# Two attention layers with dense blocks over eight 512-token sequences

A Trainium2 kernel in raw Bass, and a series of changes to it. Each change is traced through the code, then its result is given.

The kernel runs in phases that share eight PSUM banks; each phase opens its own semaphores and adds `BASE` to every one of them. In `attention_phase` each of the 128 heads is cut into four tiles of 128 queries, eight heads to a loop trip, with the last trip peeled off as a tail. TensorE writes a tile's scores into one of four `score` banks and the values to be patched in into `other`; VectorE merges them, adds the band in layer 0 and takes the negated row maximum. The Scalar engine takes the exponential and copies out the transposed probabilities, which TensorE then multiplies with the values, four heads to a group. Counting semaphores such as `score_mm`, `fixed`, `maxed`, `exped`, `turned` and `copied` order the engines, and the `_AHEAD` constants set how far each stage runs in front.

## The inputs

The reference program's inputs, by name, type and shape:

~~~text
L0_attn_x: float32 [8, 512, 128]
L0_attn_Wq: float32 [128, 128]
L0_attn_bq: float32 [128]
L0_attn_Wk: float32 [128, 128]
L0_attn_bk: float32 [128]
L0_attn_Wv: float32 [128, 128]
L0_attn_bv: float32 [128]
L0_attn_Wo: float32 [128, 128]
L0_attn_bo: float32 [128]
L0_attn_Wpk: float32 [128, 128]
L0_attn_bpk: float32 [128]
L0_attn_Wpq: float32 [128, 128]
L0_attn_bpq: float32 [128]
L0_attn_rel_emb: float32 [128, 128]
L0_ffn_W_r: float32 [128, 128]
L0_ffn_W_k: float32 [128, 128]
L0_ffn_W_v: float32 [128, 128]
L0_ffn_mu_r: float32 [128]
L0_ffn_mu_k: float32 [128]
L1_attn_Wq: float32 [128, 128]
L1_attn_Wk: float32 [128, 128]
L1_attn_Wv: float32 [128, 128]
L1_attn_u: float32 [16, 8]
L1_attn_v: float32 [16, 8]
L1_attn_Wo: float32 [128, 128]
L1_attn_bo: float32 [128]
L1_ffn_w1_w: float32 [512, 128]
L1_ffn_w1_s: float32 [512]
L1_ffn_w2_w: float32 [512, 128]
L1_ffn_w2_s: float32 [512]
L1_ffn_h1_w: float32 [512, 512]
L1_ffn_h1_s: float32 [512]
L1_ffn_h2_w: float32 [512, 512]
L1_ffn_h2_s: float32 [512]
L1_ffn_w3_w: float32 [128, 512]
L1_ffn_w3_s: float32 [128]
~~~

## The kernel

This version passes the check below. Parts that the changes do not touch are left out, as marked.

~~~python
from contextlib import ExitStack
import concourse.bass as bass
from concourse import mybir
F32 = mybir.dt.float32
BF16 = mybir.dt.bfloat16
U32 = mybir.dt.uint32
ALU = mybir.AluOpType
ACT = mybir.ActivationFunctionType
AX = mybir.AxisListType
B, T, C = 8, 512, 128
H = 16
DH = C // H
NT = T // 128
NHEAD = B * H
SPAN = 64
REL = 2 * SPAN
HID = 512
KH = HID // 128
EPS = 1e-5
Q_PART = [0, 0, 0, 1, 1, 2]
K_PART = [0, 1, 2, 0, 1, 0]
NTERM = len(Q_PART)
SR = NTERM * DH
R0 = SR + 3
R1 = 2 * SR
KHI, KLO, QLO, QHI = range(4)
GROUP = 4
NG = NHEAD // GROUP
UNROLL = 8
SCORE_AHEAD, EXP_AHEAD = 6, 5
CORR_AHEAD, KEY_AHEAD, LOAD_AHEAD = 4, 6, 7
PITCH_A = SPAN + T + SPAN
PITCH_B = 3 * REL
WIN = 2 * REL
VC = DH + 1
VW = 32
BASE = 32
SCALE = {0: (3 * DH) ** -0.5, 1: DH ** -0.5}
def build(nc, t):
    top = ExitStack()
    with top:
        sems, held = {}, ExitStack()
        def sem(name):
            if name not in sems:
                sems[name] = held.enter_context(nc.semaphore(name))
            return sems[name]
        def start_phase():
            with nc.Block() as block:
                @block.sync
                def _(sp):
                    for handle in sems.values():
                        sp.sem_inc(handle, BASE)
        def end_phase():
            with nc.Block() as block:
                @block.sync
                def _(sp):
                    for handle in sems.values():
                        sp.sem_clear(handle)
            held.close()
            sems.clear()
        bank = [top.enter_context(nc.psum_tensor(f"bank{i}", [128, 512], F32)) for i in range(8)]
        def dram(name, shape, dt):
            return nc.dram_tensor(name, shape, dt, kind="Internal").ap()
# ... lines 64 to 70 left out
        def tables_phase():
            with ExitStack() as ctx:
                def sb(name, shape, dt=F32):
                    return ctx.enter_context(nc.sbuf_tensor(name, shape, dt))
# ... lines 75 to 93 left out
                with nc.Block() as block:
                    @block.sync
                    def _(sp):
# ... lines 97 to 112 left out
                        for i in range(3):
                            sp.dma_start(table[:, SR + i, 0:REL], kparts[i][:, 0:REL]).then_inc(s_out, 16)
                            sp.dma_start(table[:, SR + i, REL:2 * REL], zeros[0:H, 0:REL]).then_inc(s_out, 16)
                        for b in range(B):
                            own = slice(b * H, b * H + H)
                            sp.dma_start(stack[0][own, SR:R0, KLO, :], ones[:, :]).then_inc(s_out, 16)
                            sp.dma_start(stack[0][own, SR:R0, KHI, :], ones[:, :]).then_inc(s_out, 16)
                            sp.dma_start(stack[0][own, SR:R0, QLO, :], zeros[0:SR, :]).then_inc(s_out, 16)
                            for i in range(3):
                                sp.dma_start(stack[0][own, SR + i, QHI, :], kparts[i][:, REL:REL + T]).then_inc(s_out, 16)
                        n_out = 4 * (2 + 2 * NT) + 2 * NTERM + 6 + 6 * B
                        sp.wait_ge(s_out, BASE + 16 * n_out)
                    @block.tensor
                    def _(pe):
                        pe.wait_ge(s_in, BASE + 16 * 8)
                        pe.matmul(bank[0][:, 0:REL], wpk[:, :], relt[:, :], start=True, stop=True).then_inc(s_ps, 1)
                        pe.matmul(bank[1][:, 0:REL], wpq[:, :], relt[:, :], start=True, stop=True).then_inc(s_ps, 1)
                        pe.wait_ge(s_e, BASE + 4)
                        pe.matmul(bank[2][0:H, 0:REL + 1], negblock[:, :], e[:, :], start=True, stop=True).then_inc(s_kps, 1)
                    @block.scalar
                    def _(act):
                        act.wait_ge(s_in, BASE + 16 * 8)
                        nc.scalar.activation(sc[:, 0:1], cols[:, 0:1], ACT.Identity, scale=SCALE[0]).then_inc(s_col, 1)
                        nc.scalar.activation(sc[:, 1:2], cols[:, 3:4], ACT.Identity, scale=SCALE[0]).then_inc(s_col, 1)
                        act.wait_ge(s_ps, BASE + 2)
                        nc.scalar.activation(pk[:, :], bank[0][:, 0:REL], ACT.Identity, bias=cols[:, 2:3]).then_inc(s_pk, 1)
                        act.wait_ge(s_col, BASE + 2)
                        nc.scalar.activation(pq[:, :], bank[1][:, 0:REL], ACT.Identity, bias=sc[:, 1:2], scale=SCALE[0]).then_inc(s_pk, 1)
                    @block.vector
                    def _(v):
# ... lines 143 to 146 left out
                        v.wait_ge(s_pk, BASE + 2)
                        v.tensor_tensor(bias[:, QLO:QLO + 1], sc[:, 0:1], pq[:, 0:1], ALU.add).then_inc(s_d, 1)
                        v.tensor_tensor(bias[:, QHI:QHI + 1], sc[:, 0:1], pq[:, last:REL], ALU.add).then_inc(s_d, 1)
                        v.tensor_tensor(bias[:, KLO:KLO + 1], cols[:, 1:2], pk[:, 0:1], ALU.add).then_inc(s_d, 1)
                        v.tensor_tensor(bias[:, KHI:KHI + 1], cols[:, 1:2], pk[:, last:REL], ALU.add).then_inc(s_d, 1)
                        v.tensor_scalar(d[:, 0, :], pq[:, :], pq[:, 0:1], None, ALU.subtract).then_inc(s_d, 1)
# ... lines 153 to 189 left out
                with nc.Block() as block:
                    @block.sync
                    def _(sp):
# ... lines 193 to 195 left out
                        with sp.Fori(0, B) as b:
# ... lines 197 to 204 left out
                            for j in range(NTERM):
                                rows = slice(DH * j, DH * j + DH)
                                sp.dma_start(stack[0][own, rows, KHI:KLO + 1, :], part[K_PART[j]][:, KHI:KLO + 1, :]).then_inc(p_out, 16)
                                sp.dma_start(stack[0][own, rows, QLO:QHI + 1, :], part[Q_PART[j]][:, QLO:QHI + 1, :]).then_inc(p_out, 16)
                            sp.wait_ge(p_v, BASE + b + 1)
                            sp.sem_inc(held_off, 1)
# ... lines 211 to 214 left out
                    def _(pe):
                        pe.wait_ge(w_in, BASE + 16 * 4)
                        with pe.Fori(0, B) as b:
                            pe.wait_ge(x_in, BASE + 16 * b + 16)
                            pe.wait_ge(p_full, BASE + b)
                            pe.wait_ge(p_v, BASE + b)
                            pe.matmul(bank[0][:, :], wq[:, :], xt[:, :], start=True, stop=True).then_inc(p_ps, 1)
                            pe.matmul(bank[1][:, :], wk[:, :], xt[:, :], start=True, stop=True).then_inc(p_ps, 1)
                            for n in range(NT):
                                last = pe.matmul(bank[2][:, n * 128:(n + 1) * 128], xt[:, n * 128:(n + 1) * 128], wv[:, :],
                                                 start=True, stop=True)
                            last.then_inc(v_ps, 1)
                    @block.scalar
                    def _(act):
                        with act.Fori(0, B) as b:
                            act.wait_ge(p_ps, BASE + 2 * b + 2)
                            act.wait_ge(p_lo, BASE + b)
                            for arr, src, scale in ((QLO, 0, SCALE[0]), (QHI, 0, SCALE[0]), (KLO, 1, 1.0), (KHI, 1, 1.0)):
                                last = nc.scalar.activation(full[:, arr, :], bank[src][:, :], ACT.Identity,
                                                            bias=bias[:, arr:arr + 1], scale=scale)
                            last.then_inc(p_full, 1)
                            act.wait_ge(p_full, BASE + b + 1)
                            act.wait_ge(p_out, BASE + 16 * n_out * b)
                            nc.scalar.copy(part[0][:, :, :], full[:, :, :]).then_inc(p_hi, 1)
# ... lines 239 to 257 left out
        def attention_phase(layer):
            rel = layer == 0
            with ExitStack() as ctx:
                def sb(name, shape, dt=F32):
                    return ctx.enter_context(nc.sbuf_tensor(f"a{layer}_{name}", shape, dt))
                def s(name):
                    return sem(f"a{layer}_{name}")
                rows = R0 if rel else R1
                stk = [sb(f"stk{i}", [rows, 4, T], BF16) for i in range(UNROLL)]
                vs = sb("vs", [128, GROUP * NT * VC + VW - VC])
                prob = [sb(f"prob{i}", [128, NT, T]) for i in range(2)]
                probt = [sb(f"probt{i}", [128, NT, T]) for i in range(GROUP)]
                negmax = [sb(f"negmax{i}", [128, NT]) for i in range(2)]
                ident = sb("ident", [128, 128])
                mask = sb("mask", [128, 128], U32)
                outs = sb("outs", [128, T])
                if rel:
                    tab = [sb(f"tab{i}", [R0, 2 * REL], BF16) for i in range(UNROLL)]
                    keyside = [sb(f"keyside{i}", [128, T]) for i in range(2)]
                    sheared = [sb(f"sheared{i}", [128, T]) for i in range(4)]
                    corr = [sb(f"corr{i}", [128, NT, REL]) for i in range(2)]
                    band = [sb(f"band{i}", [128, NT, WIN]) for i in range(2)]
                score = bank[0:4]
                rbank, tbank, cbank = bank[5:8]
                other = bank[4:5] if rel else bank[4:6]
                s_const, s_pad, held_off = s("const"), s("pad"), s("held_off")
                stk_in = [s(f"stk_in{i}") for i in range(UNROLL)]
                v_in = s("v_in")
                score_mm, fixed, mid_fixed, added, maxed, exped = (s(n) for n in ("score_mm", "fixed", "mid_fixed", "added", "maxed", "exped"))
                turned, copied, pv_mm, out_copied, out_written = (s(n) for n in ("turned", "copied", "pv_mm", "out_copied", "out_written"))
                if rel:
                    key_mm, key_copied, a_written, corr_mm, corr_copied, b_written = (
                        s(n) for n in ("key_mm", "key_copied", "a_written", "corr_mm", "corr_copied", "b_written"))
                    sheared_in = [s(f"sheared_in{i}") for i in range(4)]
                    band_in = [s(f"band_in{i}") for i in range(2)]
                poskey_in = s("poskey_in")
                class Head:
                    def __init__(self, i, at):
                        self.i, self.slot = i + at // UNROLL, at % UNROLL
                        self.n = UNROLL * i + at
                    def use(self, ring):
                        return (UNROLL // ring) * self.i + self.slot // ring
                def cut(n):
                    return min(T, 128 * n + (REL + SPAN if rel else 128))
                def fix_cols(n):
                    a = 128 * n + (SPAN if rel else 0)
                    return a, min(T, a + 128)
                def mid_cols(n):
                    return 128 * n + 1, min(T, 128 * n + 129)
                def win_cols(n):
                    a, e = 128 * n - SPAN, 128 * n - SPAN + WIN
                    return max(a, 0), min(e, T), max(a, 0) - a
                def hold(q, event, value):
                    q.wait_ge(event, BASE + value)
                    q.sem_inc(held_off, 1)
                per_stk = 32
                def head_load(sp, h):
                    j = h.slot
                    if rel:
                        sp.dma_start(stk[j][:, :, :], stack[0][h.n]).then_inc(stk_in[j], 16)
                        sp.dma_start(tab[j][:, :], table[h.n % H]).then_inc(stk_in[j], 16)
                    else:
                        sp.dma_start(stk[j][0:SR, KLO:QHI + 1, :], stack[1][h.n, 0:SR]).then_inc(stk_in[j], 16)
                        sp.dma_start(stk[j][SR:R1, QLO:QHI + 1, :], stack[1][h.n, SR:R1, 1:3, :]).then_inc(stk_in[j], 16)
                def shear_a_write(sp, h):
                    hold(sp, key_copied, h.n + 1)
                    sp.dma_start(shear_a[h.slot % 4, :, SPAN:SPAN + T], keyside[h.slot % 2][:, :]).then_inc(a_written, 16)
                def shear_a_read(sp, h):
                    hold(sp, a_written, 16 * (h.n + 1))
                    skew = bass.AP(shear_a.tensor, (h.slot % 4) * 128 * PITCH_A, [[PITCH_A + 1, 128], [1, T]])
                    sp.dma_start(sheared[h.slot % 4][:, :], skew).then_inc(sheared_in[h.slot % 4], 16)
                def shear_b_write(sp, h):
                    hold(sp, corr_copied, h.n + 1)
                    dst = shear_b[h.slot % 4].rearrange("(n p) c -> p n c", p=128)[:, :, REL:2 * REL]
                    sp.dma_start(dst, corr[h.slot % 2][:, :, :]).then_inc(b_written, 16)
                def shear_b_read(sp, h):
                    hold(sp, b_written, 16 * (h.n + 1))
                    skew = bass.AP(shear_b.tensor, (h.slot % 4) * T * PITCH_B + REL,
                                   [[PITCH_B - 1, 128], [128 * PITCH_B, NT], [1, WIN]])
                    sp.dma_start(band[h.slot % 2][:, :, :], skew).then_inc(band_in[h.slot % 2], 16)
                def sync_step(sp, i, j, left):
                    n = UNROLL * i + j
                    if rel and left > CORR_AHEAD:
                        shear_a_write(sp, Head(i, j + CORR_AHEAD + 1))
                    if rel and left > 1:
                        hold(sp, added, 4 * (n + 1))
                        shear_b_read(sp, Head(i, j + 2))
                    if rel and left > 2:
                        shear_b_write(sp, Head(i, j + 3))
                    if left > LOAD_AHEAD - 1:
                        hold(sp, maxed, 4 * n)
                        head_load(sp, Head(i, j + LOAD_AHEAD))
                    if rel and left > CORR_AHEAD:
                        shear_a_read(sp, Head(i, j + CORR_AHEAD + 1))
                start_phase()
                with nc.Block() as block:
                    @block.sync
                    def _(sp):
                        if rel:
                            head_load(sp, Head(0, 0))
                        sp.dma_start(vs[:, 0:GROUP * NT * VC], values[0]).then_inc(v_in, 16)
                        sp.dma_start(ident[:, :], t["ident"]).then_inc(s_const, 16)
                        sp.dma_start(mask[:, :], t[f"mask{layer}"]).then_inc(s_const, 16)
                        if not rel:
                            for i in range(UNROLL):
                                for j in range(NTERM):
                                    sp.dma_start(stk[i][SR + DH * j:SR + DH * j + DH, KLO, :],
                                                 t["poskey"][K_PART[j]]).then_inc(poskey_in, 16)
                        for j in range(1 if rel else 0, LOAD_AHEAD):
                            head_load(sp, Head(0, j))
                        if rel:
                            for j in range(4):
                                shear_a_write(sp, Head(0, j))
# ... lines 371 to 381 left out
                        for j in range(UNROLL):
                            sync_step(sp, NHEAD // UNROLL - 1, j, UNROLL - 1 - j)
                        sp.wait_ge(out_written, BASE + 16 * NG)
                    def score_tile(pe, h, n):
                        tile, k = 4 * h.n + n, stk[h.slot]
                        q = slice(128 * n, 128 * n + 128)
                        c = cut(n)
                        if n == 0:
                            pe.wait_ge(stk_in[h.slot], BASE + per_stk * (h.i + 1))
                        pe.wait_ge(exped, BASE + tile - 3)
                        lo = SR if rel else R1
                        pe.matmul(score[n][:, 0:c], k[0:lo, QLO, q], k[0:lo, KLO, 0:c], start=True, stop=True)
                        khi = KHI if rel else KLO
                        if c < T:
                            pe.matmul(score[n][:, c:T], k[:, QHI, q], k[:, khi, c:T], start=True, stop=True)
                        oth = other[n % len(other)]
                        pe.wait_ge(fixed if rel else mid_fixed, BASE + tile + 1 - len(other))
                        a, e = fix_cols(n)
                        last = pe.matmul(oth[:, 0:e - a], k[:, QHI, q], k[:, khi, a:e], start=True, stop=True)
                        if not rel:
                            a, e = mid_cols(n)
                            last = pe.matmul(oth[:, 128:128 + e - a], k[0:SR, QLO, q], k[0:SR, KLO, a:e],
                                             start=True, stop=True)
                        last.then_inc(score_mm, 1)
                    def turn(pe, h, k):
                        if k == 0:
                            pe.wait_ge(exped, BASE + 4 * h.n + 4)
                        pe.wait_ge(copied, BASE + 4 * h.n + k)
                        for n in range(NT):
                            last = pe.transpose(tbank[:, n * 128:(n + 1) * 128], prob[h.slot % 2][:, n, k * 128:(k + 1) * 128], ident[:, :])
                        last.then_inc(turned, 1)
                    def weigh(pe, h, k):
                        if k == 0:
                            pe.wait_ge(v_in, BASE + 16 * (h.use(GROUP) + 1))
                            pe.wait_ge(out_copied, BASE + h.use(GROUP))
                        pe.wait_ge(copied, BASE + 4 * h.n + k + 1)
                        for j in range(GROUP):
                            at = VC * (NT * j + k)
                            pe.matmul(cbank[32 * j:32 * j + VW, :], vs[:, at:at + VW], probt[j][:, k, :],
                                      start=(k == 0), stop=(k == NT - 1)).then_inc(pv_mm, 1)
                    def key_side(pe, h, corrs):
                        pe.wait_ge(stk_in[h.slot], BASE + per_stk * (h.i + 1))
                        pe.wait_ge(key_copied, BASE + h.n)
                        pe.wait_ge(corr_copied, BASE + corrs)
                        pe.matmul(rbank[:, :], tab[h.slot][:, 0:REL], stk[h.slot][:, KLO, :], start=True, stop=True).then_inc(key_mm, 1)
                    def correction(pe, h, keys):
                        pe.wait_ge(sheared_in[h.slot % 4], BASE + 16 * (h.use(4) + 1))
                        pe.wait_ge(key_copied, BASE + keys)
                        pe.wait_ge(corr_copied, BASE + h.n)
                        for n in range(NT):
                            q = slice(128 * n, 128 * n + 128)
                            pe.matmul(rbank[:, q], sheared[h.slot % 4][:, q], ident[:, :], start=True, stop=False)
                            last = pe.matmul(rbank[:, q], stk[h.slot][0:SR, QLO, q], tab[h.slot][0:SR, REL:2 * REL], start=False, stop=True)
                        last.then_inc(corr_mm, 1)
                    def ahead(i, j, k, tiles):
                        return Head(i, j + (k + tiles) // NT), (k + tiles) % NT
                    def tensor_step(pe, i, j, left):
                        own = Head(i, j)
                        for k in range(NT):
                            if left >= (k + SCORE_AHEAD) // NT:
                                score_tile(pe, *ahead(i, j, k, SCORE_AHEAD))
                            turn(pe, own, k)
                            if k and j % GROUP == GROUP - 1:
                                weigh(pe, own, k - 1)
                            if rel and k == 1 and left >= KEY_AHEAD:
                                key_side(pe, Head(i, j + KEY_AHEAD), own.n + CORR_AHEAD)
                        if rel and left >= CORR_AHEAD:
                            keys = own.n + KEY_AHEAD + 1 if left >= KEY_AHEAD else NHEAD
                            correction(pe, Head(i, j + CORR_AHEAD), keys)
                        if j % GROUP == GROUP - 1:
                            weigh(pe, own, NT - 1)
                    @block.tensor
                    def _(pe):
                        pe.wait_ge(s_const, BASE + 32)
                        if not rel:
                            pe.wait_ge(poskey_in, BASE + 16 * UNROLL * NTERM)
                        if rel:
                            for j in range(KEY_AHEAD):
                                key_side(pe, Head(0, j), 0)
                            for j in range(CORR_AHEAD):
                                correction(pe, Head(0, j), KEY_AHEAD)
                        for n in range(SCORE_AHEAD):
                            score_tile(pe, *ahead(0, 0, 0, n))
                        pe.wait_ge(s_pad, BASE + 1)
                        with pe.Fori(0, NHEAD // UNROLL - 1) as i:
                            for j in range(UNROLL):
                                tensor_step(pe, i, j, NHEAD)
                        for j in range(UNROLL):
                            tensor_step(pe, NHEAD // UNROLL - 1, j, UNROLL - 1 - j)
                    def mix(v, h, n):
                        v.wait_ge(score_mm, BASE + 4 * h.n + n + 1)
                        a, e = fix_cols(n)
                        v.sem_inc(held_off, 1)
                        v.copy_predicated(score[n][:, a:e], mask[:, 0:e - a], other[n % len(other)][:, 0:e - a]).then_inc(fixed, 1)
                    def finish(v, h, n):
                        v.wait_ge(fixed, BASE + 4 * h.n + n + 1)
                        if rel:
                            if n == 0:
                                v.wait_ge(band_in[h.slot % 2], BASE + 16 * (h.use(2) + 1))
                            a, e, w = win_cols(n)
                            v.tensor_tensor(score[n][:, a:e], score[n][:, a:e], band[h.slot % 2][:, n, w:w + e - a], ALU.add).then_inc(added, 1)
                        else:
                            a, e = mid_cols(n)
                            v.sem_inc(held_off, 1)
                            v.copy_predicated(score[n][:, a:e], ident[:, 0:e - a].bitcast(U32),
                                              other[n % len(other)][:, 128:128 + e - a]).then_inc(mid_fixed, 1)
                    def row_max(v, h, n):
                        v.wait_ge(added if rel else mid_fixed, BASE + 4 * h.n + n + 1)
                        if n == 0:
                            v.wait_ge(exped, BASE + 4 * (h.n - 1))
                        v.tensor_reduce(negmax[h.slot % 2][:, n:n + 1], score[n][:, :], AX.X, ALU.max, negate=True).then_inc(maxed, 1)
                    def key_out(v, h):
                        v.wait_ge(key_mm, BASE + h.n + 1)
                        v.wait_ge(a_written, BASE + 16 * (h.n - 1))
                        v.tensor_copy(keyside[h.slot % 2][:, :], rbank[:, :]).then_inc(key_copied, 1)
                    @block.vector
                    def _(v):
                        v.memset(vs[:, GROUP * NT * VC:], 0.0).then_inc(s_pad, 1)
                        v.wait_ge(s_const, BASE + 32)
                        if rel:
                            for j in range(KEY_AHEAD):
                                key_out(v, Head(0, j))
                        for n in range(SCORE_AHEAD):
                            mix(v, *ahead(0, 0, 0, n))
                            if n:
                                row_max(v, *ahead(0, 0, 0, n - 1))
                            finish(v, *ahead(0, 0, 0, n))
                        def vector_step(i, j, left):
                            for k in range(NT):
                                if left >= (k + SCORE_AHEAD) // NT:
                                    mix(v, *ahead(i, j, k, SCORE_AHEAD))
                                if left >= (k + SCORE_AHEAD - 1) // NT:
                                    row_max(v, *ahead(i, j, k, SCORE_AHEAD - 1))
                                if left >= (k + SCORE_AHEAD) // NT:
                                    finish(v, *ahead(i, j, k, SCORE_AHEAD))
                                if rel and k == 1 and left >= KEY_AHEAD:
                                    key_out(v, Head(i, j + KEY_AHEAD))
                        with v.Fori(0, NHEAD // UNROLL - 1) as i:
                            for j in range(UNROLL):
                                vector_step(i, j, NHEAD)
                        for j in range(UNROLL):
                            vector_step(NHEAD // UNROLL - 1, j, UNROLL - 1 - j)
                    def exp_tile(act, h, n):
                        act.wait_ge(maxed, BASE + 4 * h.n + n + 1)
                        if n == 0:
                            act.wait_ge(turned, BASE + 4 * (h.n - 1))
                        nc.scalar.activation(prob[h.slot % 2][:, n, :], score[n][:, :], ACT.Exp,
                                             bias=negmax[h.slot % 2][:, n:n + 1]).then_inc(exped, 1)
                    def copy_turned(act, h, k):
                        act.wait_ge(turned, BASE + 4 * h.n + k + 1)
                        act.wait_ge(pv_mm, BASE + 16 * h.use(GROUP))
                        nc.scalar.copy(probt[h.slot % GROUP][:, k, :], tbank[:, :]).then_inc(copied, 1)
                    def corr_out(act, h):
                        act.wait_ge(corr_mm, BASE + h.n + 1)
                        act.wait_ge(b_written, BASE + 16 * (h.n - 1))
                        nc.scalar.copy(corr[h.slot % 2][:, :, :], rbank[:, :].rearrange("p (n r) -> p n r", n=NT)).then_inc(corr_copied, 1)
                    @block.scalar
                    def _(act):
                        if rel:
                            for j in range(CORR_AHEAD):
                                corr_out(act, Head(0, j))
                        for n in range(EXP_AHEAD):
                            exp_tile(act, *ahead(0, 0, 0, n))
                        def scalar_step(i, j, left):
                            own = Head(i, j)
                            for k in range(NT):
                                copy_turned(act, own, k)
                                if left >= (k + EXP_AHEAD) // NT:
                                    exp_tile(act, *ahead(i, j, k, EXP_AHEAD))
                            if rel and left >= CORR_AHEAD:
                                corr_out(act, Head(i, j + CORR_AHEAD))
                            if j % GROUP == GROUP - 1:
                                g = own.use(GROUP)
                                hold(act, pv_mm, 16 * (g + 1))
                                if left:
                                    act.dma_start(vs[:, 0:GROUP * NT * VC], values[g + 1]).then_inc(v_in, 16)
                                act.wait_ge(out_written, BASE + 16 * g)
                                nc.scalar.copy(outs[:, :], cbank[:, :]).then_inc(out_copied, 1)
                                hold(act, out_copied, g + 1)
                                act.dma_start(heads_out[bass.ts(g, GROUP)], outs[:, :]).then_inc(out_written, 16)
                        with act.Fori(0, NHEAD // UNROLL - 1) as i:
                            for j in range(UNROLL):
                                scalar_step(i, j, NHEAD)
                        for j in range(UNROLL):
                            scalar_step(NHEAD // UNROLL - 1, j, UNROLL - 1 - j)
        def dense_phase(layer):
            first = layer == 0
            with ExitStack() as ctx:
                def sb(name, shape, dt=F32):
                    return ctx.enter_context(nc.sbuf_tensor(f"d{layer}_{name}", shape, dt))
                def s(name):
                    return sem(f"d{layer}_{name}")
                loads = []
                def const(name, shape, src, dt=F32):
                    tile = sb(name, shape, dt)
                    loads.append((tile, src))
                    return tile
                ident = const("ident", [128, 128], t["ident"])
                wo = const("wo", [C, C], t["WoT"] if first else t["Wo"])
                bo = const("bo", [128, C], (t["bo"] if first else t["bo1"]).partition_broadcast(128))
                if first:
                    w_r, w_k, w_v = (const(n, [C, C], t[n]) for n in ("W_rT", "W_kT", "W_vT"))
# ... lines 584 to 636 left out
                def norm_pool(p, b, i):
                    p.wait_ge(e[f"mv{i}"], BASE + b + 1)
                    p.sem_inc(held_off, 1)
                    p.tensor_scalar(veps[:, :], mv[:, :, 1], EPS, None, ALU.add).then_inc(e[f"ve{i}"], 1)
                    p.wait_ge(e[f"ve{i}"], BASE + b + 1)
                    p.tensor_tensor(rstd[:, :], veps[:, :], half[:, :], ALU.pow).then_inc(e[f"rs{i}"], 1)
                def flip(pe, dst, src, event):
                    for n in range(NT):
                        last = pe.transpose(dst[:, n * 128:(n + 1) * 128], src[:, n, :], ident[:, :])
                    last.then_inc(event, 1)
                def by_token(pe, dst, src, w, event):
                    for n in range(NT):
                        last = pe.matmul(dst[:, n * 128:(n + 1) * 128], src[:, n * 128:(n + 1) * 128], w, start=True, stop=True)
                    last.then_inc(event, 1)
# ... lines 651 to 653 left out
                with nc.Block() as block:
# ... lines 655 to 693 left out
                    def _(pe):
                        pe.wait_ge(c_in, BASE + 16 * len(loads))
                        with pe.Fori(0, B) as b:
                            pe.wait_ge(e["normed"], BASE + b + 1)
# ... lines 698 to 703 left out
                            if first:
                                flip(pe, bank[1], x1, e["tr1"])
                                pe.wait_ge(e["mixed"], BASE + b + 1)
                                pe.matmul(bank[2][:, :], w_k[:, :], xk[:, :], start=True, stop=True).then_inc(e["k_mm"], 1)
                                pe.wait_ge(e["vt"], BASE + b)
                                by_token(pe, bank[3], xr, w_r[:, :], e["r_mm"])
# ... lines 710 to 715 left out
                                pe.matmul(bank[0][:, :], wq[:, :], xt2[:, :], start=True, stop=True)
                                pe.matmul(bank[1][:, :], wqs[:, :], xt2[:, :], start=True, stop=True).then_inc(e["qk_mm"], 1)
                                by_token(pe, bank[3], xt2, wv[:, :], e["v_mm"])
                            else:
                                flip(pe, bank[7], x1, e["tr1"])
                                pe.wait_ge(e["xt1"], BASE + b + 1)
                                for m in range(KH):
                                    col = slice(128 * m, 128 * m + 128)
                                    pe.matmul(bank[m][:, :], w1[:, col], xt1[:, 1:1 + T], start=True, stop=True).then_inc(e["w1_mm"], 1)
                                    pe.matmul(bank[4 + m][:, :], w2[:, col], xt1[:, 1:1 + T], start=True, stop=True).then_inc(e["w2_mm"], 1)
                                pe.wait_ge(e["ha"], BASE + KH * b + KH)
                                for m in range(KH):
# ... lines 728 to 744 left out
                    def _(p):
                        p.memset(half[:, :], -0.5).then_inc(ready, 1)
                        p.wait_ge(ready, BASE + 1)
                        with p.Fori(0, B) as b:
                            norm_pool(p, b, 1)
                            norm_pool(p, b, 2)
                            if first:
                                p.wait_ge(e["qk"], BASE + b + 1)
                                p.tensor_tensor(rot[:, 1, :], qv[:, 1, :], trig[:, 1, :], ALU.mult)
                                p.tensor_tensor(rot[:, 3, :], qv[:, 1, :], trig[:, 3, :], ALU.mult).then_inc(e["r1"], 1)
                    @block.scalar
                    def _(act):
                        act.wait_ge(c_in, BASE + 16 * len(loads))
                        if first:
                            nc.scalar.activation(uvs[:, :], uv[:, :], ACT.Identity, scale=SCALE[1]).then_inc(uvs_in, 1)
                            act.wait_ge(uvs_in, BASE + 1)
                        with act.Fori(0, B) as b:
                            act.wait_ge(e["tr1"], BASE + b + 1)
                            nc.scalar.copy(xt1[:, 1:1 + T], bank[1 if first else 7][:, :]).then_inc(e["xt1"], 1)
                            if first:
                                act.wait_ge(e["r_mm"], BASE + b + 1)
# ... lines 766 to 792 left out
                    def _(v):
                        if first:
# ... lines 795 to 798 left out
                            v.wait_ge(fill, BASE + 5)
                        v.wait_ge(c_in, BASE + 16 * len(loads))
                        with v.Fori(0, B) as b:
                            v.wait_ge(e["head_in"], BASE + 32 * b + 32)
# ... lines 803 to 839 left out
                            v.wait_ge(e["gated"], BASE + b + 1)
                            v.tensor_tensor(pre[:, :, :], drop[:, :, :], x1[:, :, :], ALU.add).then_inc(e["added"], 1)
                            v.wait_ge(e["added"], BASE + b + 1)
                            v.wait_ge(e["f_stored"], BASE + 16 * b)
                            norm_vector(v, b, pre, x2, 2)
# ... lines 845 to 875 left out
def _tables(np):
# ... lines 877 to 892 left out
    return {
        "ident": np.eye(128, dtype=np.float32), "mask0": (c >= p).astype(np.uint32), "mask1": (c >= p + 2).astype(np.uint32),
        "negblock": block, "trig": np.ascontiguousarray(np.tile(trig, (H, 1, 1)).astype(np.float32)),
        "poskey": np.stack(bits),
    }
def kernel(**inputs):
# ... lines 899 to 904 left out
    def tr(x):
        return np.ascontiguousarray(x.T)
    def col(x):
        return np.ascontiguousarray(x.reshape(C, 1))
# ... lines 909 to 927 left out
    for n, v in arrays.items():
        dt = BF16 if n == "poskey" else mybir.dt.from_np(v.dtype)
        if n == "poskey":
            t[n] = nc.dram_tensor("in_" + n, v.shape, mybir.dt.uint16, kind="ExternalInput").ap().bitcast(BF16)
        else:
            t[n] = nc.dram_tensor("in_" + n, v.shape, dt, kind="ExternalInput").ap()
    t["out"] = nc.dram_tensor("out_0", (B, T, C), F32, kind="ExternalOutput").ap()
# ... lines 935 to 938 left out
~~~

## The check

Each version is built for the chip and then run in the instruction-level simulator with its race detector on. The run must end, and the outputs must be finite and agree with the reference within bounds. A version can fail by a data race (a PSUM bank conflict among them), a semaphore race, a deadlock, NaN or inf, wrong values, a read of memory that it has not written, or a refusal by the build. The simulator fills memory that was never written with NaN and refuses most reads of bytes that still belong to an earlier tile.

## Change 1, to the kernel above

~~~diff
--- before.py
+++ after.py
@@ -27,7 +27,7 @@
 GROUP = 4
 NG = NHEAD // GROUP
 UNROLL = 8
-SCORE_AHEAD, EXP_AHEAD = 6, 5
+SCORE_AHEAD, EXP_AHEAD = 6, 4
 CORR_AHEAD, KEY_AHEAD, LOAD_AHEAD = 4, 6, 7
 PITCH_A = SPAN + T + SPAN
 PITCH_B = 3 * REL
~~~

The change lowers `EXP_AHEAD` from 5 to 4, so the Scalar engine's `exp_tile` calls run four tiles ahead of `copy_turned` instead of five. Two things are to be checked: whether every `exped` count awaited in `score_tile`, `turn` and `row_max` is reached without a cycle of waits, and whether the prologue, loop and tail together issue `exp_tile` exactly once per tile.

Let m = 4·`own.n` + k. Scalar's prologue issues tiles 0 to 3, and its step m issues `copy_turned` for tile m, then `exp_tile` for tile m+4. The calls ahead of `copy_turned` m thus bring `exped` to BASE + m+4. At step m TensorE asks for m+3 in `score_tile` (tile m+6) and, for k == 0, m+4 in `turn`. VectorE's `row_max` of tile m+5 asks for m+1 when that tile has n == 0.

The deepest supplier, `exp_tile` of tile m+3, needs `turned` at m from TensorE step m-1 and `maxed` at m+4 from VectorE step m-2. When Scalar reaches `hold(act, pv_mm, 16 * (g + 1))`, `exped` has 4·`own.n`+8 suppliers issued, and the score tiles ahead of the last `weigh` ask for 4·`own.n`+6. Every `exped` wait of step m thus rests on steps before m, so no circle closes.

The prologue covers tiles 0 to 3, and 15·8·4 = 480 loop steps cover 4 to 483. In the tail `(k + EXP_AHEAD) // NT` is 1, so j = 0 to 6 add 28 tiles, ending at 511.

Verdict: it passes the check.

Result: the version passed the check.

## Change 2, to the kernel above

This one passes the check and is taken as given; a later change starts from it.

~~~diff
--- before.py
+++ after.py
@@ -540,14 +540,14 @@
                         if rel:
                             for j in range(CORR_AHEAD):
                                 corr_out(act, Head(0, j))
-                        for n in range(EXP_AHEAD):
+                        for n in range(SCORE_AHEAD - 1):
                             exp_tile(act, *ahead(0, 0, 0, n))
                         def scalar_step(i, j, left):
                             own = Head(i, j)
                             for k in range(NT):
                                 copy_turned(act, own, k)
-                                if left >= (k + EXP_AHEAD) // NT:
-                                    exp_tile(act, *ahead(i, j, k, EXP_AHEAD))
+                                if left >= (k + SCORE_AHEAD - 1) // NT:
+                                    exp_tile(act, *ahead(i, j, k, SCORE_AHEAD - 1))
                             if rel and left >= CORR_AHEAD:
                                 corr_out(act, Head(i, j + CORR_AHEAD))
                             if j % GROUP == GROUP - 1:
~~~

## Change 3, on top of change 2

~~~diff
--- before.py
+++ after.py
@@ -278,8 +278,7 @@
                     corr = [sb(f"corr{i}", [128, NT, REL]) for i in range(2)]
                     band = [sb(f"band{i}", [128, NT, WIN]) for i in range(2)]
                 score = bank[0:4]
-                rbank, tbank, cbank = bank[5:8]
-                other = bank[4:5] if rel else bank[4:6]
+                other, rbank, tbank, cbank = bank[4:8]
                 s_const, s_pad, held_off = s("const"), s("pad"), s("held_off")
                 stk_in = [s(f"stk_in{i}") for i in range(UNROLL)]
                 v_in = s("v_in")
@@ -394,13 +393,14 @@
                         khi = KHI if rel else KLO
                         if c < T:
                             pe.matmul(score[n][:, c:T], k[:, QHI, q], k[:, khi, c:T], start=True, stop=True)
-                        oth = other[n % len(other)]
-                        pe.wait_ge(fixed if rel else mid_fixed, BASE + tile + 1 - len(other))
+                        pe.wait_ge(fixed, BASE + tile)
+                        if not rel:
+                            pe.wait_ge(mid_fixed, BASE + tile)
                         a, e = fix_cols(n)
-                        last = pe.matmul(oth[:, 0:e - a], k[:, QHI, q], k[:, khi, a:e], start=True, stop=True)
+                        last = pe.matmul(other[:, 0:e - a], k[:, QHI, q], k[:, khi, a:e], start=True, stop=True)
                         if not rel:
                             a, e = mid_cols(n)
-                            last = pe.matmul(oth[:, 128:128 + e - a], k[0:SR, QLO, q], k[0:SR, KLO, a:e],
+                            last = pe.matmul(other[:, 128:128 + e - a], k[0:SR, QLO, q], k[0:SR, KLO, a:e],
                                              start=True, stop=True)
                         last.then_inc(score_mm, 1)
                     def turn(pe, h, k):
@@ -468,25 +468,24 @@
                                 tensor_step(pe, i, j, NHEAD)
                         for j in range(UNROLL):
                             tensor_step(pe, NHEAD // UNROLL - 1, j, UNROLL - 1 - j)
-                    def mix(v, h, n):
-                        v.wait_ge(score_mm, BASE + 4 * h.n + n + 1)
+                    def fix(v, h, n):
+                        tile = 4 * h.n + n
+                        v.wait_ge(score_mm, BASE + tile + 1)
                         a, e = fix_cols(n)
                         v.sem_inc(held_off, 1)
-                        v.copy_predicated(score[n][:, a:e], mask[:, 0:e - a], other[n % len(other)][:, 0:e - a]).then_inc(fixed, 1)
-                    def finish(v, h, n):
-                        v.wait_ge(fixed, BASE + 4 * h.n + n + 1)
+                        v.copy_predicated(score[n][:, a:e], mask[:, 0:e - a], other[:, 0:e - a]).then_inc(fixed, 1)
+                        v.wait_ge(fixed, BASE + tile + 1)
                         if rel:
                             if n == 0:
                                 v.wait_ge(band_in[h.slot % 2], BASE + 16 * (h.use(2) + 1))
                             a, e, w = win_cols(n)
                             v.tensor_tensor(score[n][:, a:e], score[n][:, a:e], band[h.slot % 2][:, n, w:w + e - a], ALU.add).then_inc(added, 1)
+                            v.wait_ge(added, BASE + tile + 1)
                         else:
                             a, e = mid_cols(n)
                             v.sem_inc(held_off, 1)
-                            v.copy_predicated(score[n][:, a:e], ident[:, 0:e - a].bitcast(U32),
-                                              other[n % len(other)][:, 128:128 + e - a]).then_inc(mid_fixed, 1)
-                    def row_max(v, h, n):
-                        v.wait_ge(added if rel else mid_fixed, BASE + 4 * h.n + n + 1)
+                            v.copy_predicated(score[n][:, a:e], ident[:, 0:e - a].bitcast(U32), other[:, 128:128 + e - a]).then_inc(mid_fixed, 1)
+                            v.wait_ge(mid_fixed, BASE + tile + 1)
                         if n == 0:
                             v.wait_ge(exped, BASE + 4 * (h.n - 1))
                         v.tensor_reduce(negmax[h.slot % 2][:, n:n + 1], score[n][:, :], AX.X, ALU.max, negate=True).then_inc(maxed, 1)
@@ -502,18 +501,11 @@
                             for j in range(KEY_AHEAD):
                                 key_out(v, Head(0, j))
                         for n in range(SCORE_AHEAD):
-                            mix(v, *ahead(0, 0, 0, n))
-                            if n:
-                                row_max(v, *ahead(0, 0, 0, n - 1))
-                            finish(v, *ahead(0, 0, 0, n))
+                            fix(v, *ahead(0, 0, 0, n))
                         def vector_step(i, j, left):
                             for k in range(NT):
                                 if left >= (k + SCORE_AHEAD) // NT:
-                                    mix(v, *ahead(i, j, k, SCORE_AHEAD))
-                                if left >= (k + SCORE_AHEAD - 1) // NT:
-                                    row_max(v, *ahead(i, j, k, SCORE_AHEAD - 1))
-                                if left >= (k + SCORE_AHEAD) // NT:
-                                    finish(v, *ahead(i, j, k, SCORE_AHEAD))
+                                    fix(v, *ahead(i, j, k, SCORE_AHEAD))
                                 if rel and k == 1 and left >= KEY_AHEAD:
                                     key_out(v, Head(i, j + KEY_AHEAD))
                         with v.Fori(0, NHEAD // UNROLL - 1) as i:
~~~

The change makes `other` one bank in both layers and fuses `mix`, `finish` and `row_max` into `fix`, which completes a tile before starting the next. Two things are to be checked: whether the `fixed` and `mid_fixed` waits in `score_tile` cover every earlier read of `other`, and whether the `exped` and `band_in` waits inside `fix` can always be met.

For tile t, TensorE writes `other` behind `pe.wait_ge(fixed, BASE + tile)` and, in layer 1, also `pe.wait_ge(mid_fixed, BASE + tile)`. Each `fix` reads `other` in the copy that raises `fixed` by one and, in layer 1, in the copy that raises `mid_fixed` by one. Counts of t mean that the reads of tiles 0 to t-1 have ended. Tile t's own reads wait for `score_mm` at t+1, raised by the tile's last write of `other`. Writes and reads of the bank alternate.

With n == 0, `fix` asks for `exped` at t-4. It has already passed `score_mm`, and TensorE issued those matmuls behind `exped` at t-3, so the count is there.

For head h from 4 on, `shear_b_read` stands in sync step h-2, behind `added` at 4(h-1), supplied by `fix` on earlier heads. `shear_b_write` needs `corr_copied` at h+1; Scalar issues that `corr_out` after `exp_tile` of tile 4h-8, and the `maxed`, `turned` and `corr_mm` counts that the two wait on need `fix` of no tile past 4h-8. Heads 0 to 3 have their `corr_out` in Scalar's prologue, ahead of every `exp_tile`. `fix` of tile 4h comes eight calls later, so `band_in` never depends on it.

Verdict: it passes the check.

Result: the version passed the check.

## Change 4, on top of change 1

~~~diff
--- before.py
+++ after.py
@@ -278,8 +278,7 @@
                     corr = [sb(f"corr{i}", [128, NT, REL]) for i in range(2)]
                     band = [sb(f"band{i}", [128, NT, WIN]) for i in range(2)]
                 score = bank[0:4]
-                rbank, tbank, cbank = bank[5:8]
-                other = bank[4:5] if rel else bank[4:6]
+                other, rbank, tbank, cbank = bank[4:8]
                 s_const, s_pad, held_off = s("const"), s("pad"), s("held_off")
                 stk_in = [s(f"stk_in{i}") for i in range(UNROLL)]
                 v_in = s("v_in")
@@ -304,6 +303,8 @@
                     return a, min(T, a + 128)
                 def mid_cols(n):
                     return 128 * n + 1, min(T, 128 * n + 129)
+                def half(n):
+                    return 256 * (n % 2)
                 def win_cols(n):
                     a, e = 128 * n - SPAN, 128 * n - SPAN + WIN
                     return max(a, 0), min(e, T), max(a, 0) - a
@@ -394,13 +395,14 @@
                         khi = KHI if rel else KLO
                         if c < T:
                             pe.matmul(score[n][:, c:T], k[:, QHI, q], k[:, khi, c:T], start=True, stop=True)
-                        oth = other[n % len(other)]
-                        pe.wait_ge(fixed if rel else mid_fixed, BASE + tile + 1 - len(other))
+                        pe.wait_ge(fixed, BASE + tile - 1)
+                        if not rel:
+                            pe.wait_ge(mid_fixed, BASE + tile - 1)
                         a, e = fix_cols(n)
-                        last = pe.matmul(oth[:, 0:e - a], k[:, QHI, q], k[:, khi, a:e], start=True, stop=True)
+                        last = pe.matmul(other[:, half(n):half(n) + e - a], k[:, QHI, q], k[:, khi, a:e], start=True, stop=True)
                         if not rel:
                             a, e = mid_cols(n)
-                            last = pe.matmul(oth[:, 128:128 + e - a], k[0:SR, QLO, q], k[0:SR, KLO, a:e],
+                            last = pe.matmul(other[:, half(n) + 128:half(n) + 128 + e - a], k[0:SR, QLO, q], k[0:SR, KLO, a:e],
                                              start=True, stop=True)
                         last.then_inc(score_mm, 1)
                     def turn(pe, h, k):
@@ -472,7 +474,7 @@
                         v.wait_ge(score_mm, BASE + 4 * h.n + n + 1)
                         a, e = fix_cols(n)
                         v.sem_inc(held_off, 1)
-                        v.copy_predicated(score[n][:, a:e], mask[:, 0:e - a], other[n % len(other)][:, 0:e - a]).then_inc(fixed, 1)
+                        v.copy_predicated(score[n][:, a:e], mask[:, 0:e - a], other[:, half(n):half(n) + e - a]).then_inc(fixed, 1)
                     def finish(v, h, n):
                         v.wait_ge(fixed, BASE + 4 * h.n + n + 1)
                         if rel:
@@ -484,7 +486,7 @@
                             a, e = mid_cols(n)
                             v.sem_inc(held_off, 1)
                             v.copy_predicated(score[n][:, a:e], ident[:, 0:e - a].bitcast(U32),
-                                              other[n % len(other)][:, 128:128 + e - a]).then_inc(mid_fixed, 1)
+                                              other[:, half(n) + 128:half(n) + 128 + e - a]).then_inc(mid_fixed, 1)
                     def row_max(v, h, n):
                         v.wait_ge(added if rel else mid_fixed, BASE + 4 * h.n + n + 1)
                         if n == 0:
~~~

The change makes `other` one bank in both layers and gives alternate tiles alternate 256-column halves of it through `half(n)`. Two things are to be checked: whether the `fixed` and `mid_fixed` waits at `tile - 1` cover the last read of the half being rewritten, and whether TensorE writes and VectorE reads of `other` are never in the same bank at once.

`half(n)` alternates between 0 and 256, and a head has four tiles, so the alternation continues across heads: tile t rewrites the half used by tile t-2. `pe.wait_ge(fixed, BASE + tile - 1)` means that the mask copies of tiles 0 to t-2 have ended, and in layer 1 `mid_fixed` says the same of the second copy. The bytes being rewritten are no longer needed.

Both halves lie in one PSUM bank, 512 fp32 columns wide. In layer 0, TensorE finishes tile 0 with a write to columns 0 to 127 of `other` and raises `score_mm` to BASE + 1. That lets `mix` of tile 0 read these columns. TensorE goes on to tile 1, whose wait is `fixed` at BASE + 0, the starting value, and writes columns 256 to 383. Nothing orders that write against VectorE's read.

The Trainium skill's page "PSUM — Partial Sum Buffer" makes two engines on one bank and quadrant a collision even at disjoint columns, with wrong data returned to the reader. Both accesses span all 128 partitions, so this is a race on the bank.

Verdict: it fails with a data race.

Result: the version failed with a data race.

~~~text
PsumBankConflict: PSUM bank conflict (core 0): DVE READ(bank4) and the earlier PE WRITE(bank4) both use PSUM bank 4, partitions 0-31, and nothing orders them: the earlier instruction is PE instruction #95 and engine DVE is only synchronized with PE instructions through #92. Two engines may not access one 2048-byte PSUM bank within the same 32-partition quadrant at the same time, reads included and whether or not their bytes overlap (here partitions 0-127 on PE and 0-127 on DVE): the bank is one single-ported RAM per partition and the hardware does not arbitrate. On trn2 the NEFF runs to completion and NRT reports TRAINIUM_NC_ERROR_TYPE_PSUM_COLLISION (NRT_EXEC_COMPLETED_WITH_ERR, code 1004), a colliding read can return corrupted data and a colliding Activation or DVE write is mostly dropped; measured for every pairing of a PE write, an Activation read or write and a DVE read or write in one block, clean across quadrants and across banks. Order the two with a semaphore wait, or put them on different banks. (neuron-cc's scheduler fences such pairs, in a pass concourse does not run; Tile serializes the accesses to each PSUM bank.)
[cut]
~~~
